# A change to a kernel

A Trainium2 kernel in raw Bass. Each change is traced through the code before it is run; then its result is given, and at the end why.

## The inputs

From the reference program:

~~~python
kernel_name = 'mk_perceiver_d2_seqx_r8_da69f1'
~~~

The reference program's inputs, by name, type and shape:

~~~text
x: float32 [2, 128, 128]
ctx_1024: float32 [2, 2048, 128]
mask_Bx1xSxS2_ff0: float32 [2, 1, 128, 2048]
L0_xattn_wq: float32 [128, 16, 8]
L0_xattn_wk: float32 [128, 16, 8]
L0_xattn_wv: float32 [128, 16, 8]
L0_xattn_wo: float32 [16, 8, 128]
L0_attn_W_dq: float32 [64, 128]
L0_attn_W_uq: float32 [128, 64]
L0_attn_W_dkv: float32 [64, 128]
L0_attn_W_uk: float32 [128, 64]
L0_attn_W_uv: float32 [128, 64]
L0_attn_W_o: float32 [128, 128]
L0_ffn_W: float32 [8, 128, 128]
L0_ffn_b: float32 [8, 128]
L0_ffn_logits: float32 [8]
L0_ffn_u: float32 [8]
L1_xattn_Wq: float32 [128, 128]
L1_xattn_Wk: float32 [128, 128]
L1_xattn_Wv: float32 [128, 128]
L1_xattn_Wo: float32 [128, 128]
L1_xattn_bo: float32 [128]
L1_attn_attn_w: float32 [384, 128]
L1_attn_attn_b: float32 [384]
L1_attn_out_w: float32 [128, 128]
L1_attn_out_b: float32 [128]
L1_ffn_router_weight: float32 [16, 128]
L1_ffn_e_bias: float32 [16]
L1_ffn_gate_w: float32 [16, 64, 128]
L1_ffn_up_w: float32 [16, 64, 128]
L1_ffn_down_w: float32 [16, 128, 64]
L1_ffn_sh_gate_w: float32 [128, 128]
L1_ffn_sh_up_w: float32 [128, 128]
L1_ffn_sh_down_w: float32 [128, 128]
~~~

## The kernel

This version passes the check below. Parts that the changes do not touch are left out, as marked.

~~~python
from contextlib import ExitStack
import numpy as np
import concourse.bass as bass
from concourse import mybir
F32 = mybir.dt.float32
BF16 = mybir.dt.bfloat16
U16 = mybir.dt.uint16
U32 = mybir.dt.uint32
I32 = mybir.dt.int32
ALU = mybir.AluOpType
ACT = mybir.ActivationFunctionType
AX = mybir.AxisListType
P = 128
B = 2
H = 16
HD = P // H
SK = 2048
NP = H // 2
NN = NP * B
KB = SK // P
PARTS = 3
SLOTS = [(0, 0), (0, 1), (0, 2), (1, 0), (1, 1), (2, 0)]
K_TIMES = [sum(kp == part for kp, _ in SLOTS) for part in range(PARTS)]
K_LOADS = 2 * PARTS
K_BASE = [sum(K_TIMES[:part]) * HD for part in range(PARTS)]
HR = len(SLOTS) * HD
HOFF = 64
VW = HD + 1
# ... lines 29 to 39 stand in the diff
E = 16
FB = E * 64 // P
FB1 = FB + 1
GROUPS = 4
SCALE = float(HD) ** -0.5
# ... lines 45 to 48 left out
PK_A = dict(x=0, wk0=256, ident=384, wq0=512, wv0=640, wo0=768)
PK_A1_W = 512
PK_A_W = 896
PK_B = dict(w_oT=0, w_uv=128, w_uk=192, wk1=256, wv1=384, wq1=512, wo1=640, aq=768, ak=896, av=1024,
            aoT=1152, router=1280, hsel=1296, qsel=1300, sel_o=1304, bq=1322, bk=1323,
# ... lines 54 to 56 left out
PK_C = dict(w_dq=0, w_uqT=128, w_dkv=256)
PK_C_W = 384
PK_R = dict(u=0, logits=8, bo1=16, bv=144, bout=272, ebias=400, ones=416)
PK_R_W = 544
PK_M = dict(gate=0, up=1152, down=2304)
# ... lines 62 to 68 left out
def perceiver_kernel(nc, packA, packB, packC, packR, packM, ffnW, ffnb, mask, ctxT, selq_d, rep_d, cm_d, out):
    with ExitStack() as ctx:
# ... lines 71 to 73 left out
        def S(name):
            if name not in sems:
                sems[name] = ctx.enter_context(nc.semaphore(name))
            return sems[name]
        bank = ctx.enter_context(nc.psum_tensor("bank", [P, 8, 512], F32))
        kfirst = nc.dram_tensor("k_first_rows", (2 * HD, PARTS, SK), BF16, kind="Internal").ap()
        kscr = nc.dram_tensor("k_scratch", (2, B, PARTS, H, HD, SK), BF16, kind="Internal").ap()
# ... lines 81 to 87 left out
        selq = sb("selq", [P, 2 * PARTS * P], BF16)
# ... lines 89 to 95 left out
        q_rows = sb("q_rows", [P, NP, B * P], BF16)
        q_rest = sb("q_rest", [P, B * P])
        q_parts = sb("q_parts", [P, PARTS, B * P], BF16)
# ... lines 99 to 115 left out
        xn = sb("xn", [P, B, P])
        xnT = sb("xnT", [P, B * P])
# ... lines 118 to 127 left out
        bq_s = sb("bq_s", [P, 1])
# ... lines 129 to 143 left out
        wsel = sb("wsel", [P, P])
        bsel = sb("bsel", [P, P])
        biases = sb("biases", [P, 3, P])
# ... lines 147 to 165 left out
        comb_parts = sb("comb_parts", [P, B, PARTS, E], BF16)
        combT = sb("combT", [PARTS * E, B * P], BF16)
# ... lines 168 to 172 left out
        def B_(k, w=P):
            return wB[:, PK_B[k]:PK_B[k] + w]
# ... lines 175 to 178 left out
        ident = A_("ident")
        ones_row = R_("ones")
        sel_o = B_("sel_o", 18)
        WK = [A_("wk0"), B_("wk1")]
        WV = [A_("wv0"), B_("wv1")]
        WQ = [A_("wq0"), B_("wq1")]
        WO = [A_("wo0"), B_("wo1")]
        def heads_ps(b):
            return bank[:, 6 + b, 256:256 + H * 9].rearrange("p (h c) -> p h c", c=9)
        x_out = bank[:, 6, P:2 * P]
# ... lines 189 to 195 stand in the diff
            bs = HALVES.get(ph, (0, 1))
            return slice(bs[0], bs[-1] + 1)
        def x_before(l, n):
            return len(X_UNIT) * l + sum(u < n for u in X_UNIT)
# ... lines 200 to 208 left out
        def load_head(eng, l, p, b, u, a):
            for kp in range(PARTS):
# ... lines 211 to 215 left out
        def first_head(eng, a):
            for kp in range(PARTS):
# ... lines 218 to 223 left out
        def _(sp):
# ... lines 225 to 228 left out
            sp.dma_start(selq[:, :].bitcast(U16), selq_d).then_inc(S("in_selq"), 16)
# ... lines 230 to 234 left out
            def store_k(l, b, half):
                sp.wait_ge(S("k_low"), 8 * l + 4 * b + 2 * half + 2)
                t = half * SK // 2
                for kp in range(PARTS):
# ... lines 239 to 243 left out
            def cross_k(l, n):
                if n % NP == (l == 0 and n < NP):
                    sp.wait_ge(S(f"k_stored{n // NP}"), 16 * 2 * PARTS * (l + 1))
# ... lines 247 to 266 left out
            sp.dma_start(biases[:, :, :].rearrange("p k d -> p (k d)"),
                         packR[0:1, PK_R["bo1"]:PK_R["bo1"] + 3 * P].to_broadcast([P, 3 * P])).then_inc(S("in_bias"), 16)
# ... lines 269 to 275 left out
            sp.dma_start(wsel[:, :], ffnW[bass.ds(idx, 1), :, :]).then_inc(S("in_sel"), 16)
            sp.dma_start(bsel[:, :], ffnb[bass.ds(idx, 1), :].to_broadcast([P, P])).then_inc(S("in_sel"), 16)
# ... lines 278 to 290 left out
        def _(pool):
# ... lines 292 to 295 left out
            def norm(ph):
                r = span(ph)
                pool.wait_ge(S("norm_var"), norms(ph))
                pool.tensor_tensor(y0[:, r], ve[:, r], mhalf[:, r], ALU.pow).then_inc(S("norm_y0"), 1)
# ... lines 300 to 304 left out
            def expand_q(l, b):
                pool.wait_ge(S("q_s"), 2 * l + b + 1)
                pool.tensor_tensor(qexp[:, b, :, :], q_s[:, b, :].unsqueeze(1).to_broadcast([P, 4, P]),
                                   B_("hsel", 4).unsqueeze(2).to_broadcast([P, 4, P]), ALU.mult) \
                    .then_inc(S("qexp"), 1)
            def bias_v(b):
                pool.wait_ge(S("v32"), 2 + b + 1)
                pool.wait_ge(S("in_bias"), 16)
                v = v32[:, b, :, 0:HD]
                pool.tensor_tensor(v, v, biases[:, 1, :].rearrange("p (h d) -> p h d", h=H), ALU.add) \
                    .then_inc(S("v_biased"), 1)
            def prep_k(l, c):
                pool.wait_ge(S("k_mid"), 4 * l + c + 1)
# ... lines 318 to 323 stand in the diff
                pool.wait_ge(S("k_staged"), 4 * l + i + 1)
                pool.wait_ge(S("k_low"), 8 * l + 4 + i)
                if l and i == 0:
                    pool.wait_ge(S("k_stored1"), 16 * 2 * PARTS)
                pool.tensor_copy(kparts[:, 0, cols], s_sb[:, i, :]).then_inc(S("k_pool"), 1)
                pool.wait_ge(S("k_pool"), done + 1)
                pool.tensor_tensor(k_rest[i][:, :], s_sb[:, i, :], kparts[:, 0, cols], ALU.subtract) \
# ... lines 331 to 334 left out
                pool.tensor_tensor(kparts[:, 2, cols], k_rest[i][:, :], kparts[:, 1, cols], ALU.subtract) \
                    .then_inc(S("k_low"), 1)
            def cross(l):
# ... lines 338 to 340 left out
                for n in range(NN):
# ... lines 342 to 348 left out
                    pool.tensor_tensor(m3[:, :, HR + 1], negm[n % 2][:, :], m3[:, :, HR], ALU.subtract) \
# ... lines 350 to 356 left out
                    if n == 11:
                        norm(("n1a", "n4a")[l])
# ... lines 359 to 361 left out
            norm("n0")
            pool.wait_ge(S("in_A"), 16)
            pool.tensor_copy(ident_b[:, :], ident).then_inc(S("idents"), 1)
# ... lines 365 to 367 left out
            cross(0)
            for c in range(4):
                prep_k(1, c)
# ... lines 371 to 378 stand in the diff
            expand_q(1, 1)
            bias_v(1)
            norm("n5")
            for f in range(2):
                pool.wait_ge(S("f_inner"), f + 1)
                pool.wait_ge(S("f_weight"), 1)
                pool.tensor_tensor(f_h[:, f, :], f_h[:, f, :], f_c[:, f, :], ALU.mult).then_inc(S("f_scaled"), 1)
        @block.scalar
        def _(act):
            act.dma_start(wR[:, :], packR).then_inc(S("in_R"), 16)
            chain = [0]
            def link(ins):
                chain[0] += 1
                ins.then_inc(S("act_link"), 1)
                act.wait_ge(S("act_link"), chain[0])
            def copy(dst, src, scale=1.0):
                return act.activation(dst, src, ACT.Copy, scale=scale)
            def prep_k(l, c):
                act.wait_ge(S("k_proj"), 4 * l + c + 1)
                if l and c == 0:
                    act.wait_ge(S("k_stored0"), 16 * 2 * PARTS)
                copy(kparts[:, 0, c * 512:(c + 1) * 512], bank[:, k_bank(l, c), :]).then_inc(S("k_high"), 1)
            def stage_k(l, i):
                act.wait_ge(S("k_ramp"), 4 * l + i + 1)
                copy(s_sb[:, i, :], bank[:, EARLY_BANK[l][i], :]).then_inc(S("k_staged"), 1)
            def prep_v(l, c):
                act.wait_ge(S("v_proj"), 8 * l + c + 1)
                copy(v_all[l][:, c // 4, c % 4 * 4:c % 4 * 4 + 4, :, 0:HD],
                     bank[:, V_BANK[l][c], :].rearrange("p (k h d) -> p k h d", k=4, h=H)).then_inc(S("v_copied"), 1)
            def norm(ph, src=bank[:, 0, 0:256]):
                act.wait_ge(S("norm_xnTp"), turns(ph))
                r = span(ph)
                copy(xnT[:, r.start * P:r.stop * P], src, -0.5).then_inc(S("norm_xnT"), 1)
            def half_q(l, b, src):
                if l:
                    act.wait_ge(S("bq_s"), 1)
                    return act.activation(q_s[:, b, :], src, ACT.Identity, bias=bq_s[:, :], scale=SCALE)
                return copy(q_s[:, b, :], src, SCALE)
            def half_k(l, b, src):
                if l:
                    return act.activation(k_s[:, b, :], src, ACT.Identity, bias=B_("bk", 1))
                return copy(k_s[:, b, :], src)
            def half_v(l, b, src):
                act.wait_ge(S("v32_ones"), b + 1)
                return copy(v32[:, b, :, 0:HD], src.rearrange("p (h d) -> p h d", d=HD))
            def query(l):
                act.wait_ge(S("q_proj"), l + 1)
                copy(q_parts[:, 0, :], bank[:, 1, 0:256], SCALE).then_inc(S("q_high"), 1)
            def put_rows(l, k):
# ... lines 428 to 433 stand in the diff
                    act.wait_ge(S("qe_rows"), g0 + n + 1)
                    copy(q_exp[n % 2][:, :], bank[:, 6, 0:P]).then_inc(S("qe_put"), 1)
                def take_o(n):
                    act.wait_ge(S("pv_done"), 4 * (g0 + n + 1))
                    copy(o_sb[n % 2][:, :], bank[:, 7, 0:P]).then_inc(S("o_taken"), 1)
# ... lines 439 to 443 left out
                def take_x(n):
                    act.wait_ge(S("x_made"), x_before(l, n) + 1)
                    if n == 9:
                        copy(oT[:, 0:P], x_out).then_inc(S("x_taken"), 1)
                    elif n == 12:
                        copy(xnT[:, 0:P], x_out, -0.5).then_inc(S("x_taken"), 1)
                    elif n == 13:
                        half_q(l, 0, x_out).then_inc(S("q_s"), 1)
                    elif n == 14:
# ... lines 453 to 455 left out
                def fold(step):
                    act.wait_ge(S("fold_p"), step)
                    if step == 1:
                        copy(v_eff[:, :], bank[0:64, 7, P:2 * P])
                        copy(w_gT[:, :], bank[:, 7, 2 * P:3 * P])
                        copy(w_g[:, :], bank[:, 7, 3 * P:4 * P]).then_inc(S("fold_c"), 1)
                    elif step == 2:
                        copy(k_effT[:, :], bank[0:64, 6, P:2 * P])
                        copy(wv_eff[:, :], bank[:, 6, 2 * P:3 * P]).then_inc(S("fold_c"), 1)
# ... lines 465 to 480 stand in the diff
                for n in range(NN):
                    for j in range(8):
                        exp_unit(n, j)
# ... lines 484 to 494 left out
            def self_attention(l):
                def exp_fill(b):
                    act.wait_ge(S("s_neg"), 2 * l + b + 1)
                    act.activation(e_fill[:, b, :].rearrange("p (g j) -> p g j", g=4),
                                   s_max_of(b), ACT.Exp,
                                   bias=B_("fill", 1)).then_inc(S("e_fill"), 1)
# ... lines 501 to 503 left out
                def flat(b):
                    act.wait_ge(S("pv_self"), 8 * l + 4 * b + 4)
                    copy(o_flat[:, b, :], bank[:, PV_BANK[b], :]).then_inc(S("o_flat2"), 1)
                act.wait_ge(S("oT_p"), l + 1)
                copy(oT[:, P:2 * P], bank[:, 4, 0:P]).then_inc(S("oT"), 1)
                if l == 0:
                    prep_v(1, 0)
                norm(("n1b", "n4b")[l], bank[:, 4, P:2 * P])
# ... lines 512 to 517 left out
                copy(s_row[:, 0, :, :].rearrange("p j q -> p (j q)"), bank[:, S_BANK[0][3], :]).then_inc(S("s_row"), 1)
# ... lines 519 to 527 left out
                if l == 0:
                    prep_v(1, 1)
                if l:
                    for b in range(B):
                        act.wait_ge(S("attT_p"), b + 1)
                        copy(attT[:, b * P:(b + 1) * P], bank[:, (3, 6)[b], 0:P]).then_inc(S("attT"), 1)
# ... lines 534 to 540 left out
            norm("n0")
            prep_k(0, 3)
            query(0)
            for i in range(4):
                stage_k(0, i)
            prep_v(0, 0)
# ... lines 547 to 551 left out
            first_head(act, 1)
            for k in range(2):
                put_rows(0, k)
            for c in range(1, V_EARLY[0]):
# ... lines 556 to 570 stand in the diff
            act.wait_ge(S("r_logits"), 1)
            act.activation(r_e[:, :, :], bank[:, 1, 0:2 * E].rearrange("p (b e) -> p b e", b=B),
                           ACT.Exp, scale=-1.0).then_inc(S("r_exp"), 1)
            def silu(f):
# ... lines 575 to 579 left out
            copy(combT[:, :], bank[0:PARTS * E, 3, 0:256]).then_inc(S("combT"), 1)
            silu(8)
            act.wait_ge(S("rep_done"), 1)
            copy(f_c[:, 0:2, :], bank[:, r_bank(0), :].rearrange("p (i t) -> p i t", i=2)).then_inc(S("f_weight"), 1)
        @block.vector
        def _(dve):
            chain = [0]
            def link(ins):
                chain[0] += 1
                ins.then_inc(S("dve_link"), 1)
                dve.wait_ge(S("dve_link"), chain[0])
# ... lines 591 to 599 left out
            def stats(b):
                link(V.bn_stats(st[:, b, :], x[:, b, :]))
                link(V.bn_aggr(mv[:, b, :], st[:, b, :]))
            def variance(ph):
                r = span(ph)
                V.tensor_scalar(ve[:, r], mv[:, r, 1], EPS, None, ALU.add).then_inc(S("norm_var"), 1)
            def rows(ph):
                bs, r = HALVES.get(ph, (0, 1)), span(ph)
                dve.wait_ge(S("norm_y0"), norms(ph))
                for b in bs:
                    last = V.scalar_tensor_tensor(yt[:, b:b + 1], y0[:, b:b + 1], ve[:, b:b + 1], y0[:, b:b + 1],
                                                  ALU.mult, ALU.mult)
                link(last)
                link(V.scalar_tensor_tensor(rstd[:, r], yt[:, r], -3.0, y0[:, r], ALU.add, ALU.mult))
                for b in bs:
                    V.tensor_scalar(xn[:, b, :], x[:, b, :], mv[:, b, 0:1], rstd[:, b:b + 1],
                                    ALU.subtract, ALU.mult).then_inc(S("norm_xn"), 1)
            def norm(ph, before=None):
                for b in range(B):
                    last = V.bn_stats(st[:, b, :], x[:, b, :])
                link(last)
                for b in range(B):
                    last = V.bn_aggr(mv[:, b, :], st[:, b, :])
                link(last)
                variance(ph)
                if before:
                    before()
                rows(ph)
            def add_out(l, b, src):
                link(V.tensor_tensor(x[:, b, :], src, x[:, b, :], ALU.add))
            def expand_k(l, b):
                dve.wait_ge(S("k_s"), 2 * l + b + 1)
                V.tensor_tensor(kexp[:, b, :, :], k_s[:, b, :].unsqueeze(1).to_broadcast([P, 4, P]),
                                B_("hsel", 4).unsqueeze(2).to_broadcast([P, 4, P]), ALU.mult).then_inc(S("kexp"), 1)
            def divide(l, b):
# ... lines 635 to 637 left out
                V.tensor_tensor(onorm[:, b, :].rearrange("p (h d) -> p h d", h=H), heads_ps(b)[:, :, 0:HD],
                                o_rec[:, b, :].unsqueeze(2).to_broadcast([P, H, HD]), ALU.mult) \
                    .then_inc(S("o_div"), 1)
            def prep_k(l, c):
                k = 4 * l + c
                cols = slice(c * 512, (c + 1) * 512)
                dve.wait_ge(S("k_high"), k + 1)
                V.tensor_tensor(k_rest[c][:, :], bank[:, k_bank(l, c), :], kparts[:, 0, cols], ALU.subtract) \
                    .then_inc(S("k_rest1"), 1)
# ... lines 647 to 657 stand in the diff
                link(V.tensor_scalar(gum[:, 36:44], gum[:, 16:24], gum[:, 33:34], None, ALU.subtract))
                dve.wait_ge(S("gum_ln"), 1)
                link(V.tensor_tensor(gum[:, 44:52], gum[:, 36:44], gum[:, 8:16], ALU.subtract))
                link(V.max(gum[:, 52:60], gum[:, 44:52]))
                V.max_index(gidx[:, :], gum[:, 52:60], gum[:, 44:52]).then_inc(S("idx"), 1)
            def put_rows(l, k):
                dve.wait_ge(S("q_placed"), l + 1)
                V.tensor_copy(q_rows[:, 2 * k:2 * k + 2, :],
                              bank[:, Q_BANK[k], :].rearrange("p (i q) -> p i q", i=2)).then_inc(S("q_rows2"), 1)
            def cross(l):
# ... lines 668 to 672 left out
                def negate(n):
                    dve.wait_ge(S("max_done"), 4 * (g0 + n + 1))
                    if g0 + n >= 2:
                        dve.wait_ge(S("m_rows"), g0 + n - 1)
# ... lines 677 to 684 stand in the diff
                for w in range(2):
                    maxima(1, w)
                for n in range(NN):
                    if n + 1 < NN:
                        maxima(n + 1, 2)
                        maxima(n + 1, 3)
                    elif l == 0:
                        prep_k(1, 1)
                        prep_k(1, 2)
                    if n + 1 < NN:
# ... lines 695 to 700 stand in the diff
                        dve.wait_ge(S("x_made"), x_before(l, n) + 1)
                        V.tensor_tensor(x[:, 0, :], x_out, x[:, 0, :], ALU.add).then_inc(S("x_taken"), 1)
                        dve.wait_ge(S("x_taken"), 3 * l + 2)
                        stats(0)
                        variance(("n1a", "n4a")[l])
                    elif n == 11:
                        rows(("n1a", "n4a")[l])
                    elif n == 14:
# ... lines 709 to 712 left out
                    elif l == 0:
                        prep_k(1, 0 if n + 1 < NN else 3)
                divide(l, 1)
            def self_attention(l, within=None):
                def s_max(b, i):
# ... lines 718 to 724 left out
                    if l and i:
                        link(last)
                        last = V.tensor_scalar(s_max_of(b), s_max_of(b), B_("nfill", 1), None, ALU.min)
                    if i:
                        last.then_inc(S("s_neg"), 1)
                def finish(b):
                    if l:
# ... lines 732 to 735 left out
                        link(V.tensor_tensor(o_fill[:, b, :, :], suf,
                                             e_fill[:, b, :].unsqueeze(2).to_broadcast([P, H, VW]), ALU.mult))
                    dve.wait_ge(S("o_back"), 2 * l + b + 1)
                    o = bank[:, BACK_BANK[b], :].rearrange("p (h w) -> p h w", w=VP)
                    if l:
                        link(V.tensor_tensor(o_fill[:, b, :, :], o_fill[:, b, :, :], o[:, :, 0:VW], ALU.add))
                        o = o_fill[:, b, :, :]
                    link(V.reciprocal(s_rec[:, b, :], o[:, :, HD]))
                    V.tensor_tensor(att[:, b, :].rearrange("p (h d) -> p h d", h=H), o[:, :, 0:HD],
                                    s_rec[:, b, :].unsqueeze(2).to_broadcast([P, H, HD]), ALU.mult) \
                        .then_inc(S("att"), 1)
                ph = ("n1b", "n4b")[l]
# ... lines 748 to 750 left out
                stats(1)
                variance(ph)
                rows(ph)
# ... lines 754 to 759 left out
                if within:
                    dve.wait_ge(S("norm_xn"), rows_of(ph, 1))
                    within()
                dve.wait_ge(S("pv_self"), 8 * l + 4)
                V.tensor_copy(o_flat[:, 0, :], bank[:, PV_BANK[0], :]).then_inc(S("o_flat"), 1)
                finish(0)
                dve.wait_ge(S("att"), 2 * l + 1)
# ... lines 767 to 777 stand in the diff
                        link(V.tensor_tensor(x[:, b, :], bank[:, PV_BANK[b], 0:P], x[:, b, :], ALU.add))
                        stats(b)
            dve.wait_ge(S("in_R"), 16)
            link(V.tensor_reduce(gum[:, 34:35], R_("logits", 8), AX.X, ALU.max))
            V.tensor_scalar(gum[:, 16:24], R_("logits", 8), gum[:, 34:35], None, ALU.subtract) \
                .then_inc(S("gum_shift"), 1)
            def gum_sum():
                dve.wait_ge(S("gum_exp"), 1)
                V.tensor_reduce(gum[:, 32:33], gum[:, 24:32], AX.X, ALU.add).then_inc(S("gum_sum"), 1)
            dve.wait_ge(S("in_A"), 16)
            norm("n0", gum_sum)
            for c in range(4):
                prep_k(0, c)
            query(0)
            dve.wait_ge(S("in_mask0"), 16)
            V.tensor_scalar(s_sb[:, 4:8, :].rearrange("p w n -> p (w n)"), mask_s[:, 0, :], 0.0, None, ALU.not_equal,
                            ALU.add, accum_out=flag_f[:, 0:1])
# ... lines 795 to 798 left out
            for k in range(2, 4):
                put_rows(0, k)
            cross(0)
            def add_bias(bias, ready):
# ... lines 803 to 818 stand in the diff
            rows("n5")
            dve.wait_ge(S("r_exp"), 1)
            link(V.tensor_scalar(r_e[:, :, :], r_e[:, :, :], 1.0, None, ALU.add))
            link(V.reciprocal(r_sc[:, :, :], r_e[:, :, :]))
            V.tensor_tensor(r_scb[:, :, :], r_sc[:, :, :],
                            bank[:, 1, 64:64 + E].unsqueeze(1).to_broadcast([P, B, E]), ALU.add).then_inc(S("r_biased"), 1)
            dve.wait_ge(S("r_biased"), 1)
            g4 = r_scb[:, :, :].rearrange("p b (g k) -> p (b g) k", k=4)
            V.tensor_tensor(r_six[:, :, 0:3], g4[:, :, 0:3], g4[:, :, 1:4], ALU.add)
            V.tensor_tensor(r_six[:, :, 3:5], g4[:, :, 0:2], g4[:, :, 2:4], ALU.add)
            link(V.tensor_tensor(r_six[:, :, 5:6], g4[:, :, 0:1], g4[:, :, 3:4], ALU.add))
# ... lines 830 to 837 left out
            for b in range(B):
                last = V.scalar_tensor_tensor(r_msk[:, b, :].rearrange("p (g k) -> p g k", k=4),
                                              r_mr[:, b, 0:4].unsqueeze(2).to_broadcast([P, GROUPS, 4]), BIGHALF,
                                              r_scb[:, b, :].rearrange("p (g k) -> p g k", k=4), ALU.is_ge, ALU.mult)
            link(last)
            link(V.tensor_scalar(r_msk[:, :, :], r_msk[:, :, :], 0.0, None, ALU.add))
# ... lines 844 to 850 left out
            link(V.scalar_tensor_tensor(r_mr2[:, :, :], r_mr2[:, :, :], BIGHALF, r_sc[:, :, :], ALU.is_ge, ALU.mult))
            link(V.tensor_reduce(r_sum[:, :], r_mr2[:, :, :], AX.X, ALU.add))
            link(V.tensor_scalar(r_sum[:, :], r_sum[:, :], 1e-20, None, ALU.add))
            link(V.reciprocal(r_sum[:, :], r_sum[:, :]))
            link(V.scalar_tensor_tensor(comb[:, :, :], r_sum[:, :].unsqueeze(2).to_broadcast([P, B, E]), ROUTED_SCALE,
                                        r_mr2[:, :, :], ALU.mult, ALU.mult))
            link(V.tensor_copy(comb_parts[:, :, 0, :], comb[:, :, :]))
            link(V.tensor_tensor(comb_rest[:, :, :], comb[:, :, :], comb_parts[:, :, 0, :], ALU.subtract))
            link(V.tensor_copy(comb_parts[:, :, 1, :], comb_rest[:, :, :]))
            V.tensor_tensor(comb_parts[:, :, 2, :], comb_rest[:, :, :], comb_parts[:, :, 1, :], ALU.subtract) \
                .then_inc(S("comb"), 1)
            for f in range(FB1):
                dve.wait_ge(S("f_silu"), f + 1)
                V.tensor_tensor(f_h[:, f, :], f_t[:, f, :], bank[:, f_bank(f), 256:512], ALU.mult) \
                    .then_inc(S("f_inner"), 1)
            for f in range(2, FB):
                dve.wait_ge(S("f_inner"), f + 1)
                dve.wait_ge(S("rep_done"), f // 2 + 1)
                V.tensor_tensor(f_h[:, f, :], f_h[:, f, :],
                                bank[:, r_bank(f // 2), f % 2 * 256:(f % 2 + 1) * 256], ALU.mult).then_inc(S("f_scaled2"), 1)
            for b in range(B):
                dve.wait_ge(S("down_done"), 1)
                V.tensor_tensor(x[:, b, :], bank[:, b, 0:P], x[:, b, :], ALU.add).then_inc(S("y_ready"), 1)
        @block.tensor
        def _(pe):
            T = nc.tensor
            def mm(out_, lhsT, rhs, start=True, stop=True, **kw):
                return T.matmul(out_, lhsT=lhsT, rhs=rhs, start=start, stop=stop, **kw)
            def keep_clock(o, n):
                for _ in range(n):
                    mm(bank[:, o, :], ident_b[:, :], selq[:, 0:512])
# ... lines 882 to 885 left out
            def early_k(l, i):
# ... lines 887 to 890 left out
                elif i >= 2:
                    pe.wait_ge(S("k_staged"), 4 + i - 1)
                mm(bank[:, EARLY_BANK[l][i], :], WK[l], ctxT_s[:, (4 + i) * 512:(5 + i) * 512]).then_inc(S("k_ramp"), 1)
            def v_tile(out_, l, t):
                return mm(out_, ctxT_s[:, t * P:(t + 1) * P], WV[l])
            def prep_v(l, c):
                used = [i for i in range(c) if V_BANK[l][i] == V_BANK[l][c]]
                if used:
                    pe.wait_ge(S("v_copied"), 8 * l + used[-1] + 1)
                for i in range(4):
                    last = v_tile(bank[:, V_BANK[l][c], i * P:(i + 1) * P], l, 4 * c + i)
                last.then_inc(S("v_proj"), 1)
            def transpose_xn(ph):
                keep_clock(*KEEP_NORM[ph])
                for b in range(B):
                    pe.wait_ge(S("norm_xn"), rows_of(ph, b))
                    last = T.transpose(bank[:, 0, b * P:(b + 1) * P], xn[:, b, :], ident)
                last.then_inc(S("norm_xnTp"), 1)
            def norm(ph):
                transpose_xn(ph)
                pe.wait_ge(S("norm_xnT"), turns(ph))
            def group(g):
                return slice(32 * g, 32 * g + 32)
            def mask(b, t, groups):
                for c in range(4):
                    for g in groups:
                        mm(bank[group(c), S_BANK[b][g], :].rearrange("p (j k) -> p j k", j=4),
                           ident_b[group(g), group(g)], cm[group(g), t, c, :].unsqueeze(1).to_broadcast([32, 4, P]),
# ... lines 919 to 926 stand in the diff
                        for g in range(4):
                            r = slice(32 * g, 32 * g + 32)
                            o = (i * PARTS + s) * P
                            last = mm(bank[:, Q_BANK[g], i * 256:(i + 1) * 256], selq[r, o:o + P],
                                      q_parts[r, s, :], start=(s == 0), stop=(s == PARTS - 1))
                last.then_inc(S("q_placed"), 1)
            def cross(l, masked):
                g0 = NN * l
                def wait_x(n):
                    taken = [u for u in X_UNIT if u < n]
                    if l or taken:
                        pe.wait_ge(S("x_taken"), 3 * l + sum(u in (9, 10, 12) for u in taken))
# ... lines 939 to 942 left out
                def make_x(n):
                    wq, wk, wv = weights_self(l)
                    if n == 9:
                        pe.wait_ge(S("o_div"), 2 * l + 1)
                        last = T.transpose(x_out, onorm[:, 0, :], ident)
                    elif n == 10:
                        last = mm(x_out, oT[:, 0:P], WO[l])
                    elif n == 12:
                        pe.wait_ge(S("norm_xn"), rows_of(("n1a", "n4a")[l], 0))
                        last = T.transpose(x_out, xn[:, 0, :], ident)
                    elif n == 13:
                        last = mm(x_out, wq, xnT[:, 0:P])
                    elif n == 14:
                        last = mm(x_out, wk, xnT[:, 0:P])
                    else:
                        last = mm(x_out, xnT[:, 0:P], wv)
                    last.then_inc(S("x_made"), 1)
                def fold(step):
                    if step == 1:
                        pe.wait_ge(S("in_C"), 32)
                        pe.wait_ge(S("v_copied"), 7)
                        mm(bank[0:64, 7, P:2 * P], B_("w_uv", 64), B_("w_oT"))
                        mm(bank[:, 7, 2 * P:3 * P], C_("w_uqT"), C_("w_dq"))
                        last = mm(bank[:, 7, 3 * P:4 * P], C_("w_dq"), C_("w_uqT"))
                    elif step == 2:
                        pe.wait_ge(S("fold_c"), 1)
                        mm(bank[0:64, 6, P:2 * P], B_("w_uk", 64), w_gT[:, :])
# ... lines 970 to 992 left out
                def a_head(n, w, a):
                    rows, keys = slice(a * HOFF, (a + 1) * HOFF), slice(w * 512, (w + 1) * 512)
                    o = bank[:, 2 * (w % 2) + a, :]
                    last = mm(o, q_rows[rows, n % NP, (n // NP) * P:(n // NP + 1) * P], kpair[n % U][rows, keys],
                              stop=not masked)
                    if masked:
                        last = mm(o, ident, mask_s[:, n // NP, keys], start=False)
                    return last
                def b_unit(n, j):
                    k, a = j // 2, j % 2
                    rows = slice(a * HOFF, (a + 1) * HOFF)
                    if j == 0:
                        pe.wait_ge(S("qe_put"), g0 + n + 1)
                    if n == 0 and j < 2:
                        pe.wait_ge(S("v_copied"), 8 * (l + 1))
                    if 8 * (g0 + n) + j >= 2:
                        pe.wait_ge(S("exp_done"), 8 * (g0 + n) + j - 1)
                    for t in range(4):
                        c = 4 * k + t
                        o = bank[:, 4 + j % 2, t * P:(t + 1) * P]
                        last = mm(o, kpair[n % U][rows, c * P:(c + 1) * P], q_exp[n % 2][rows, :], stop=not masked)
                        if masked:
                            last = mm(o, mask_s[:, n // NP, c * P:(c + 1) * P], ident, start=False)
# ... lines 1016 to 1029 left out
                def heads(n):
                    if g0 + n == 0:
                        pe.wait_ge(S("in_B"), 16)
                    pe.wait_ge(S("o_taken"), g0 + n + 1)
# ... lines 1034 to 1049 stand in the diff
                for n in range(NN):
                    for k in range(4):
                        an, aw = (n + 1, 2 + k) if k < 2 else (n + 2, k - 2)
                        if k == 3 and n + 1 < NN:
# ... lines 1054 to 1073 left out
                        elif n:
# ... lines 1075 to 1082 left out
            def self_attention(l):
                wq, wk, wv = weights_self(l)
                ph = ("n1b", "n4b")[l]
# ... lines 1086 to 1109 left out
                def subtract(b):
# ... lines 1111 to 1129 left out
                T.transpose(bank[:, 4, 0:P], onorm[:, 1, :], ident).then_inc(S("oT_p"), 1)
# ... lines 1131 to 1139 left out
                pe.wait_ge(S("norm_xn"), rows_of(ph, 1))
                T.transpose(bank[:, 4, P:2 * P], xn[:, 1, :], ident).then_inc(S("norm_xnTp"), 1)
                keep_clock(6, 2)
                pe.wait_ge(S("norm_xnT"), turns(ph))
                mm(bank[:, 4, 0:P], wk, xnT[:, P:2 * P])
                mm(bank[:, 5, 0:P], wq, xnT[:, P:2 * P]).then_inc(S("k_self"), 1)
                mm(bank[:, 6, 0:P], xnT[:, P:2 * P], wv).then_inc(S("v_self"), 1)
# ... lines 1147 to 1150 left out
                if l == 0:
                    pe.wait_ge(S("v_copied"), 8 + 1)
# ... lines 1153 to 1158 left out
                subtract(0)
# ... lines 1160 to 1164 left out
                subtract(1)
# ... lines 1166 to 1168 left out
                if l:
                    pe.wait_ge(S("v_biased"), 2)
                    w = H * VW
                    for b in range(B):
                        last = mm(bank[:, SUF_BANK, b * w:(b + 1) * w].rearrange("p (h c) -> p h c", c=VW),
                                  B_("upper"), v32[:, b, :, 0:VW])
                    last.then_inc(S("suf"), 1)
                back(0)
                keep_clock(7, 2)
                back(1)
                if l == 0:
                    prep_v(1, 1)
                else:
                    keep_clock(7, 4)
                    for b in range(B):
                        pe.wait_ge(S("att"), 3 + b)
                        T.transpose(bank[:, (3, 6)[b], 0:P], att[:, b, :], ident).then_inc(S("attT_p"), 1)
                        keep_clock(7, 2)
                        pe.wait_ge(S("attT"), b + 1)
                        mm(bank[:, PV_BANK[b], 0:P], attT[:, b * P:(b + 1) * P], B_("aoT")).then_inc(S("att_out"), 1)
# ... lines 1189 to 1191 left out
            pe.wait_ge(S("in_A"), 16)
            for c in range(3):
                prep_k(0, c)
            transpose_xn("n0")
# ... lines 1196 to 1202 stand in the diff
                pe.wait_ge(S("k_staged"), c + 1)
                prep_v(0, c)
            pe.wait_ge(S("q_split"), 1)
            pe.wait_ge(S("k_rest1"), 4)
            pe.wait_ge(S("in_selq"), 16)
            place_q()
            pe.wait_ge(S("k_staged"), 4)
            prep_v(0, 2)
# ... lines 1211 to 1215 left out
            prep_v(0, 3)
            pe.wait_ge(S("flag"), 1)
            entries = pe.value_load(flag_i[0:1, 0:1], min_val=0, max_val=P * B * SK)
            with pe.If(entries > 0):
                cross(0, True)
            with pe.Else():
# ... lines 1222 to 1246 stand in the diff
            keep_clock(7, 2)
            pe.wait_ge(S("norm_xnT"), turns("n5"))
            for b in range(B):
                mm(bank[:, 1, b * E:(b + 1) * E], xnT[:, b * P:(b + 1) * P], B_("router", E))
            mm(bank[:, 1, 64:64 + E], ones_row, R_("ebias", E)).then_inc(S("r_logits"), 1)
            pe.wait_ge(S("in_M"), 48)
            def inner(f):
                if f == 4:
                    pe.wait_ge(S("r_biased"), 1)
                elif f == 8:
                    pe.wait_ge(S("f_inner"), 2)
                o = bank[:, f_bank(f), :]
                for k, c in (("gate", 0), ("up", 256)):
                    w = wM[:, PK_M[k] + f * P:PK_M[k] + (f + 1) * P]
                    last = mm(o[:, c:c + 256], w, xnT[:, :])
# ... lines 1262 to 1268 left out
            def down(f, first, final):
# ... lines 1270 to 1273 left out
                elif f < FB:
# ... lines 1275 to 1285 left out
            for b in range(B):
                last = mm(bank[0:PARTS * E, 3, b * P:(b + 1) * P], comb_parts[:, b, :, :].rearrange("p s e -> p (s e)"),
# ... lines 1288 to 1297 left out
def constants():
    one = np.uint16(0x3F80)
    selq = np.zeros((P, 2, PARTS, P), np.uint16)
# ... lines 1301 to 1324 left out
def kernel(**inp):
# ... lines 1326 to 1328 left out
    cm, fill, upper, selq, sel_o, hsel, qsel, rep = constants()
    x = f["x"]
    ident = np.eye(P, dtype=np.float32)
# ... lines 1332 to 1336 left out
    bq, bk, bv = (ab[:, i].reshape(P) for i in range(3))
# ... lines 1338 to 1361 left out
~~~

## The check

Each version is built for the chip and then run in the instruction-level simulator with its race detector on. The run must end, and the outputs must be finite and agree with the reference within bounds. A version can fail by a data race, a semaphore race, a deadlock, NaN or inf, wrong values, a read of memory that it has not written, or a refusal by the build. The simulator fills memory that was never written with NaN and refuses most reads of bytes that still belong to an earlier tile. The race detector takes semaphore waits and drains, with what follows from them, as order. Queue order serves between TensorE's matmuls and transposes, except in the row-tile case below; on another engine it does not order a compute instruction's write after an earlier compute instruction's read, whatever the distance. It also counts as data races, when nothing orders them, two engines on one PSUM bank and 32-partition quadrant, reads included; two matmuls from different row tiles of one tiling mode into one bank and quadrant; and two Pool instructions in which different Q7 cores both read or both write the same 16 partitions, the cores being counted from each operand's start partition. A wait on an engine's compute instruction covers its earlier compute instructions. Most reads of SBUF or PSUM bytes last written under another tensor's name are refused, padding included.

## Change 1, to the kernel above

~~~diff
--- before.py
+++ after.py
@@ -29,11 +29,11 @@
 VP = 32
 Q_BANK = (0, 1, 4, 5)
 WARM = 36
-NORMS = ("n0", "n1a", "n1b", "n2", "n3", "n4a", "n4b", "n5")
-HALVES = dict(n1a=(0,), n1b=(1,), n4a=(0,), n4b=(1,))
-KEEP_NORM = dict(n0=(7, 0), n2=(5, 0), n3=(5, 8), n5=(7, 15))
+NORMS = ("n0", "n1a", "n1b", "n2a", "n2b", "n3a", "n3b", "n4a", "n4b", "n5")
+HALVES = dict(n1a=(0,), n1b=(1,), n2a=(0,), n2b=(1,), n3a=(0,), n3b=(1,), n4a=(0,), n4b=(1,))
+KEEP_NORM = dict(n0=(7, 0), n5=(7, 15))
 EARLY_BANK = ((2, 3, 6, 7), (2, 3, 2, 3))
-V_BANK = ((2, 3, 6, 2, 4, 5, 7, 4), (7, 3, 7, 6, 4, 5, 7, 4))
+V_BANK = ((2, 3, 6, 2, 4, 5, 7, 4), (7, 3, 7, 6, 4, 5, 4, 5))
 V_EARLY = (4, 4)
 K_LATE = (1, 4)
 U = 4
@@ -189,7 +189,7 @@
         def norms(ph):
             return NORMS.index(ph) + 1
         def turns(ph):
-            return sum(HALVES.get(p) != (0,) for p in NORMS[:NORMS.index(ph) + 1])
+            return sum(p not in ("n1a", "n4a") for p in NORMS[:NORMS.index(ph) + 1])
         def rows_of(ph, b):
             return sum(len(HALVES.get(p, (0, 1))) for p in NORMS[:NORMS.index(ph)]) + HALVES.get(ph, (0, 1)).index(b) + 1
         def span(ph):
@@ -318,6 +318,15 @@
                 cols = slice(c * 512, (c + 1) * 512)
                 pool.tensor_tensor(kparts[:, 2, cols], k_rest[c][:, :], kparts[:, 1, cols], ALU.subtract) \
                     .then_inc(S("k_low"), 1)
+            def split_q():
+                q = slice(P, 2 * P)
+                pool.wait_ge(S("q_full"), 2)
+                pool.tensor_tensor(q_rest[:, q], q_rest[:, q], q_parts[:, 0, q], ALU.subtract).then_inc(S("q_pool"), 1)
+                pool.wait_ge(S("q_pool"), 1)
+                pool.tensor_copy(q_parts[:, 1, q], q_rest[:, q]).then_inc(S("q_pool"), 1)
+                pool.wait_ge(S("q_pool"), 2)
+                pool.tensor_tensor(q_parts[:, 2, q], q_rest[:, q], q_parts[:, 1, q], ALU.subtract) \
+                    .then_inc(S("q_split2"), 1)
             def split_k(l, i):
                 cols = slice((4 + i) * 512, (5 + i) * 512)
                 done = 3 * (4 * l + i)
@@ -371,8 +380,9 @@
             clear_v(1)
             norm("n1b")
             expand_q(0, 1)
-            norm("n2")
-            norm("n3")
+            for ph in ("n2a", "n2b", "n3a", "n3b"):
+                norm(ph)
+            split_q()
             cross(1)
             bias_v(0)
             norm("n4b")
@@ -428,6 +438,10 @@
                 act.wait_ge(S("q_placed"), l + 1)
                 copy(q_rows[:, 2 * k:2 * k + 2, :], bank[:, Q_BANK[k], :].rearrange("p (i q) -> p i q", i=2)) \
                     .then_inc(S("q_rows"), 1)
+            def half_rows(b, k, o):
+                act.wait_ge(S("q_placed"), 2 + b + k)
+                copy(q_rows[:, 4 * k:4 * k + 4, b * P:(b + 1) * P].rearrange("p (g i) q -> p g i q", g=2),
+                     bank[:, o:o + 2, 0:2 * P].rearrange("p g (i q) -> p g i q", i=2)).then_inc(S("q_rows"), 1)
             def cross(l):
                 g0 = NN * l
                 def put_qe(n):
@@ -465,16 +479,19 @@
                     else:
                         copy(wk_eff[:, :], x_out).then_inc(S("fold_c"), 1)
                 k1_after = {(14, 7): 0, (15, 2): 1, (15, 4): 2, (15, 6): 3}
-                if l:
-                    for k in range(2):
-                        put_rows(l, k)
-                else:
+                if l == 0:
                     act.wait_ge(S("gum_sum"), 1)
                     act.activation(gum[:, 33:34], gum[:, 32:33], ACT.Ln).then_inc(S("gum_lse"), 1)
                     act.wait_ge(S("gum_lse"), 1)
                     act.activation(gum[:, 62:63], gum[:, 33:34], ACT.Exp, scale=-1.0)
                 for c in range(V_EARLY[l], 8):
                     prep_v(l, c)
+                    if l and c == 4:
+                        act.wait_ge(S("q_proj"), 3)
+                        copy(q_parts[:, 0, P:2 * P], bank[:, 5, 0:P], SCALE).then_inc(S("q_full"), 1)
+                        copy(q_rest[:, P:2 * P], bank[:, 5, 0:P], SCALE).then_inc(S("q_full"), 1)
+                    elif l and c > 5:
+                        half_rows(1, c - 6, 6)
                 put_qe(0)
                 if l == 0:
                     fold(1)
@@ -556,15 +573,19 @@
                 prep_v(0, c)
             cross(0)
             self_attention(0)
-            for c in range(2, 4):
-                prep_v(1, c)
-            for i in range(2):
-                stage_k(1, i)
-            norm("n2")
-            for i in range(2, 4):
-                stage_k(1, i)
-            norm("n3")
-            query(1)
+            stage_k(1, 0)
+            norm("n2a", bank[:, 0, 0:P])
+            stage_k(1, 1)
+            prep_v(1, 2)
+            norm("n2b", bank[:, 0, P:2 * P])
+            prep_v(1, 3)
+            norm("n3a", bank[:, 0, 0:P])
+            act.wait_ge(S("q_proj"), 2)
+            copy(q_parts[:, 0, 0:P], bank[:, 1, 0:P], SCALE).then_inc(S("q_high"), 1)
+            stage_k(1, 2)
+            half_rows(0, 0, 0)
+            stage_k(1, 3)
+            norm("n3b", bank[:, 6, 0:P])
             cross(1)
             self_attention(1)
             norm("n5")
@@ -647,11 +668,12 @@
                 dve.wait_ge(S("k_rest1"), k + 1)
                 V.tensor_copy(kparts[:, 1, cols], k_rest[c][:, :]).then_inc(S("k_mid"), 1)
             def query(l):
+                q = slice(0, P if l else 2 * P)
                 dve.wait_ge(S("q_high"), l + 1)
-                link(V.scalar_tensor_tensor(q_rest[:, :], bank[:, 1, 0:256], SCALE, q_parts[:, 0, :],
+                link(V.scalar_tensor_tensor(q_rest[:, q], bank[:, 1, q], SCALE, q_parts[:, 0, q],
                                             ALU.mult, ALU.subtract))
-                link(V.tensor_copy(q_parts[:, 1, :], q_rest[:, :]))
-                V.tensor_tensor(q_parts[:, 2, :], q_rest[:, :], q_parts[:, 1, :], ALU.subtract) \
+                link(V.tensor_copy(q_parts[:, 1, q], q_rest[:, q]))
+                V.tensor_tensor(q_parts[:, 2, q], q_rest[:, q], q_parts[:, 1, q], ALU.subtract) \
                     .then_inc(S("q_split"), 1)
             def choose():
                 dve.wait_ge(S("gum_lse"), 1)
@@ -677,8 +699,9 @@
                     V.tensor_reduce(negm[n % 2][:, :], mx[n % 2][:, :, :].rearrange("p w a -> p a w"), AX.X, ALU.max,
                                     negate=True).then_inc(S("neg_done"), 1)
                 if l:
-                    for k in range(2, 4):
-                        put_rows(l, k)
+                    dve.wait_ge(S("q_placed"), 2)
+                    V.tensor_copy(q_rows[:, 4:8, 0:P].rearrange("p (g i) q -> p g i q", g=2),
+                                  bank[:, 4:6, 0:2 * P].rearrange("p g (i q) -> p g i q", i=2)).then_inc(S("q_rows2"), 1)
                 for w in range(4):
                     maxima(0, w)
                 negate(0)
@@ -695,6 +718,9 @@
                         negate(n + 1)
                     if l == 0 and n == 2:
                         choose()
+                    if l and n == 4:
+                        add_bias(biases[:, 0, :], lambda: dve.wait_ge(S("in_bias"), 16))
+                        V.tensor_scalar(bq_s[:, :], B_("bq", 1), SCALE, None, ALU.mult).then_inc(S("bq_s"), 1)
                     if n == 8:
                         divide(l, 0)
                     elif n == 10:
@@ -767,11 +793,14 @@
                 if l == 0:
                     link(V.tensor_tensor(x[:, 0, :], att[:, 0, :], x[:, 0, :], ALU.add))
                     stats(0)
+                    variance("n2a")
                 finish(1)
                 dve.wait_ge(S("att"), 2 * l + 2)
                 if l == 0:
+                    rows("n2a")
                     link(V.tensor_tensor(x[:, 1, :], att[:, 1, :], x[:, 1, :], ALU.add))
                     stats(1)
+                    variance("n2b")
                 else:
                     for b in range(B):
                         dve.wait_ge(S("att_out"), b + 1)
@@ -803,16 +832,24 @@
                 ready()
                 link(V.tensor_tensor(x[:, :, :], x[:, :, :], bias.unsqueeze(1).to_broadcast([P, B, P]), ALU.add))
             self_attention(0)
-            variance("n2")
-            rows("n2")
-            dve.wait_ge(S("norm_xn"), rows_of("n2", 1))
-            add_bias(bsel[:, :], lambda: dve.wait_ge(S("in_sel"), 32))
-            dve.wait_ge(S("ff_out"), 1)
-            link(V.tensor_tensor(x[:, :, :], bank[:, 1, 0:256].rearrange("p (b d) -> p b d", b=B), x[:, :, :], ALU.add))
-            norm("n3")
+            def add_choice(ph, b):
+                dve.wait_ge(S("norm_xn"), rows_of(ph, b))
+                link(V.tensor_tensor(x[:, b, :], x[:, b, :], bsel[:, :], ALU.add))
+            def add_ff(b):
+                dve.wait_ge(S("ff_out"), b + 1)
+                link(V.tensor_tensor(x[:, b, :], bank[:, (1, 4)[b], 0:P], x[:, b, :], ALU.add))
+                stats(b)
+                variance(("n3a", "n3b")[b])
+            dve.wait_ge(S("in_sel"), 32)
+            add_choice("n2a", 0)
+            add_ff(0)
+            rows("n2b")
+            add_choice("n2b", 1)
+            rows("n3a")
+            add_ff(1)
             query(1)
-            add_bias(biases[:, 0, :], lambda: dve.wait_ge(S("in_bias"), 16))
-            V.tensor_scalar(bq_s[:, :], B_("bq", 1), SCALE, None, ALU.mult).then_inc(S("bq_s"), 1)
+            rows("n3b")
+            dve.wait_ge(S("norm_xn"), rows_of("n3b", 1))
             cross(1)
             self_attention(1, lambda: add_bias(biases[:, 2, :], lambda: None))
             variance("n5")
@@ -919,8 +956,27 @@
                            stop=False)
             def weights_self(l):
                 return (B_("aq"), B_("ak"), B_("av")) if l else (w_g[:, :], wk_eff[:, :], wv_eff[:, :])
-            def query(l):
-                mm(bank[:, 1, 0:256], WQ[l], xnT[:, :]).then_inc(S("q_proj"), 1)
+            def query():
+                mm(bank[:, 1, 0:256], WQ[0], xnT[:, :]).then_inc(S("q_proj"), 1)
+            def half_query(b, o):
+                pe.wait_ge(S("norm_xnT"), turns(("n3a", "n3b")[b]))
+                mm(bank[:, o, 0:P], WQ[1], xnT[:, b * P:(b + 1) * P]).then_inc(S("q_proj"), 1)
+            def half_turn(ph, out_):
+                b = HALVES[ph][0]
+                pe.wait_ge(S("norm_xn"), rows_of(ph, b))
+                T.transpose(out_, xn[:, b, :], ident).then_inc(S("norm_xnTp"), 1)
+            def half_ff(ph, b, o):
+                pe.wait_ge(S("norm_xnT"), turns(ph))
+                mm(bank[:, o, 0:P], xnT[:, b * P:(b + 1) * P], wsel[:, :]).then_inc(S("ff_out"), 1)
+            def half_place(b, groups, o):
+                for i in range(2):
+                    for s in range(PARTS):
+                        for g in groups:
+                            r = slice(32 * g, 32 * g + 32)
+                            c = (i * PARTS + s) * P
+                            last = mm(bank[:, o[g % len(o)], i * P:(i + 1) * P], selq[r, c:c + P],
+                                      q_parts[r, s, b * P:(b + 1) * P], start=(s == 0), stop=(s == PARTS - 1))
+                last.then_inc(S("q_placed"), 1)
             def place_q():
                 for i in range(2):
                     for s in range(PARTS):
@@ -1034,16 +1090,31 @@
                     mm(heads_ps(n // NP)[:, n % NP * 2:n % NP * 2 + 2, :], o_sb[n % 2][:, :], sel_o) \
                         .then_inc(S("o_heads"), 1)
                 k1_at = {(14, 3): 0, (15, 0): 1, (15, 1): 2, (15, 2): 3}
-                keep_clock(7, 4 * l)
-                pe.wait_ge(S("q_rows"), 2 * (l + 1))
-                pe.wait_ge(S("q_rows2"), 2 * (l + 1))
-                pe.wait_ge(S("v_copied"), 8 * l + V_EARLY[l])
+                pe.wait_ge(S("q_rows"), 2 + l)
+                pe.wait_ge(S("q_rows2"), 2 + l)
+                if l == 0:
+                    pe.wait_ge(S("v_copied"), V_EARLY[0])
                 for i, (n, w) in enumerate([(0, 0), (0, 1), (0, 2), (0, 3), (1, 0), (1, 1)]):
+                    if l and i == 1:
+                        pe.wait_ge(S("k_staged"), 8)
                     a_ready(n, w)
                     a_head(n, w, 0)
                     a_head(n, w, 1).then_inc(S("a_done"), 1)
+                    if l and i == 1:
+                        half_query(1, 5)
+                    elif l and i == 2:
+                        pe.wait_ge(S("q_full"), 2)
+                    elif l and i == 3:
+                        pe.wait_ge(S("q_split2"), 1)
+                        pe.wait_ge(S("v_copied"), 8 + 4)
+                        half_place(1, (0, 1), (6, 7))
+                    elif l and i == 4:
+                        pe.wait_ge(S("q_rows"), 4)
+                        half_place(1, (2, 3), (6, 7))
                     if 1 <= i < 5:
                         prep_v(l, V_EARLY[l] + i - 1)
+                if l:
+                    pe.wait_ge(S("q_rows"), 5)
                 put_exp(0)
                 if l == 0:
                     fold(1)
@@ -1196,7 +1267,7 @@
             prep_k(0, 3)
             pe.wait_ge(S("norm_xnT"), turns("n0"))
             pe.wait_ge(S("in_A2"), 16)
-            query(0)
+            query()
             for i in range(4):
                 early_k(0, i)
             for c in range(2):
@@ -1222,25 +1293,27 @@
                 cross(0, False)
             self_attention(0)
             pe.wait_ge(S("att"), 2)
-            for c in range(2, 4):
-                prep_v(1, c)
             pe.wait_ge(S("v_copied"), 8 + 2)
             for i in range(2):
                 early_k(1, i)
-            norm("n2")
+            half_turn("n2a", bank[:, 0, 0:P])
+            keep_clock(5, 2)
             pe.wait_ge(S("in_sel"), 32)
-            for b in range(B):
-                last = mm(bank[:, 1, b * P:(b + 1) * P], xnT[:, b * P:(b + 1) * P], wsel[:, :])
-            last.then_inc(S("ff_out"), 1)
+            half_ff("n2a", 0, 1)
+            for c in range(2, 4):
+                prep_v(1, c)
+            half_turn("n2b", bank[:, 0, P:2 * P])
+            keep_clock(5, 2)
+            half_ff("n2b", 1, 4)
+            half_turn("n3a", bank[:, 0, 0:P])
+            keep_clock(5, 2)
+            half_query(0, 1)
             for i in range(2, 4):
                 early_k(1, i)
-            norm("n3")
-            query(1)
-            keep_clock(5, 9)
             pe.wait_ge(S("q_split"), 2)
-            pe.wait_ge(S("v_copied"), 8 + 4)
-            pe.wait_ge(S("k_staged"), 4 + 4)
-            place_q()
+            half_place(0, range(4), (0, 1, 4, 5))
+            half_turn("n3b", bank[:, 6, 0:P])
+            keep_clock(7, 2)
             cross(1, False)
             self_attention(1)
             transpose_xn("n5")
~~~

### Trace

1. Hunks in order.
- NORMS, HALVES: n2 and n3 become n2a/n2b and n3a/n3b. KEEP_NORM loses n2 and n3. V_BANK[1][6] and [7] become 4 and 5.
- `turns` excludes only n1a and n4a.
- Pool gains `split_q` (q_rest, q_parts batch 1; q_full, q_pool, q_split2) and four half norms.
- ACT gains `half_rows`, takes batch 1's query from bank 5 inside cross(1), and has a new order before cross(1).
- DVE: `query` is halved for l=1, there is one q_rows2 copy from banks 4:6, the bo1 bias and bq_s move to n==4, variance/rows n2a move into self_attention, and add_choice/add_ff are new.
- PE gains half_query, half_turn, half_ff and half_place, interleaves half_query and half_place in cross(1)'s six first (n, w) steps, and has a new order before cross(1).

2. Norm counters. `norms`: n2a=4, n2b=5, n3a=6, n3b=7, n4a=8. DVE's variances run n2a, n2b (both in self_attention), n3a, n3b, and Pool's loop runs in the same order. `rows_of`: n0 has 2, n1a and n1b one each, so n2a=5, n2b=6, n3a=7, n3b=8. DVE's rows calls run n2a, n2b, n3a, n3b, so these agree. `turns`: n0=1, n1b=2, n2a=3, n2b=4, n3a=5, n3b=6, n4b=7, n5=8. Each has exactly one norm_xnTp and one norm_xnT increment. Counts match.

3. Can DVE overwrite norm state still being read by an earlier DVE instruction? `rows` links its yt and rstd steps; only the xn write is unlinked, and it reads x, mv and rstd. x[:,0] is next written in add_choice("n2a",0), after `dve.wait_ge(S("norm_xn"), rows_of(ph, b))`. stats(0) in add_ff(0) comes after the same wait. For batch 1, add_choice("n2b",1) waits for 6 before touching x or mv. ve[:,0] is rewritten by variance n3a only after Pool's read (norm_y0) and the linked yt step. The reads of n3a and n3b are covered by the wait for rows_of("n3b",1) before cross(1), hence before the bias at n==4.

4. xn across engines. rows("n3a") overwrites xn[:,0], which half_turn n2a reads; add_ff(0) has waited ff_out 1, from a later PE matmul. rows("n3b") overwrites xn[:,1] after ff_out 2. xnT: ACT's n3a copy waits for half_turn n3a, issued after half_ff n2a; TensorE matmuls complete in order, so the read is done. Likewise n3b after half_ff n2b.

5. Banks before cross(1).
- Bank 0: n2b's transpose follows half_ff n2a's wait on norm_xnT 3, so ACT's read is over. n3a's follows norm_xnT 4.
- Bank 1: half_ff n2a writes, DVE add_ff(0) reads. half_query(0,1) waits norm_xnT 5, which descends from rows("n3a") after add_ff(0).
- ACT reads bank 1 for q_high, and DVE reads it only after q_high reaches 2. half_place waits q_split 2.
- Bank 4: add_ff(1) precedes query(1) on DVE, so q_split 2 covers it. Bank 5 held only keep_clock output since PE waited on late DVE and ACT work (att 2, v_copied 10).
- Banks 2 and 3: early_k(1,2) and (1,3) wait k_staged 5 and 6.
- Bank 6: half_turn n3b writes over V chunk 3. ACT's prep_v(1,3) precedes its norm n3a, whose norm_xnT 5 PE awaited. Bank 7's chunk 2 is covered likewise.

6. Queue order as a deadlock question. ACT: stage 0, n2a, stage 1, V2, n2b, V3, n3a, q_high, stage 2, half_rows(0,0), stage 3, n3b. PE: early 0 and 1, turn n2a, ff 0, V2, V3, turn n2b, ff 1, turn n3a, half_query 0, early 2 and 3, half_place 0, turn n3b. DVE: rows n2a, choice 0, ff 0, rows n2b, choice 1, rows n3a, ff 1, query, rows n3b. early_k(1,3) needs stage 1, long done. half_place needs query(1), which needs q_high, before stage 2. Every wait points to something reachable, so no cycle.

7. Placement counts. place_q makes q_placed 1, half_place(0) makes 2, the two batch-1 calls make 3 and 4. `half_rows` waits 2+b+k: 2, 3, 4. q_rows: 2 from layer 0, then 3, 4, 5; PE waits 3, 4, 5. q_rows2: 2, then 3; PE waits 3. Layout: group g goes to q_rows 2g+i. Groups 0,1 in banks 0,1 fill rows 0:4; groups 2,3 in banks 4,5 fill 4:8; batch 1 uses banks 6,7 twice with k=0,1. Shapes [P,2,2,128] match on both sides.

8. Row tiles. half_place(1,(0,1),(6,7)) puts group 0 in bank 6 and group 1 in bank 7; the next call puts groups 2 and 3 there, different row tiles in the same banks. `pe.wait_ge(S("q_rows"), 4)` follows ACT's copy, which waited q_placed 3 on the last matmul of the first call. That is a real order. Within a bank, i=0 finishes its three parts before i=1's start, so clearing bits loses nothing.

9. Cross(1) by hand.
- i=0: banks 0,1, after q_rows 3.
- i=1: k_staged 8 frees banks 2,3. half_query(1,5) writes bank 5 after q_rows2 3, then V4 goes to bank 4.
- ACT: V4, then q_proj 3 (1+1+1), two copies raise q_full to 2.
- i=2: q_full 2, then V5 into bank 5, so ACT's reads are done.
- i=3: q_split2, v_copied 12, half_place into 6,7, then V6 into bank 4 after v_copied 13.
- ACT: V6, half_rows(1,0), q_rows 4.
- i=4: half_place, then V7 into bank 5 after v_copied 14. ACT: V7, half_rows(1,1), q_rows 5.
- PE awaits 5 before put_exp touches bank 6. b_unit's banks 4 and 5 wait v_copied 16.
No cycle here.

10. Could Pool's split_q stall something i=0..1 needs? It waits for q_full, after i=1. The place of split_k(1,·) in Pool is not printed, but it handles chunks 4..7, batch 1 of the context, needed only from n=8. Batch 0's prep_k(1,c) precedes. a_ready's body is left out; heads 0 and 1 use batch 0 keys. Pool's three steps each wait on q_pool, the in-place subtraction is elementwise, and all operands are SBUF.

11. Values. Batch 1's rest is SCALE times bank minus its bf16 part, the same split. The bias bo1 enters x at n==4, after n3 statistics and before x_out's add at n==10. bq_s is awaited at n==13. `add_bias` is defined before cross(1) runs. Early heads read only q_rows columns 0:P; batch 1 starts at n=8, after q_rows 5.

12. Weighing. No fault was found in the printed lines. The riskiest new access is the second half_place over banks 6 and 7, closed by the q_rows 4 wait. Left-out code (a_ready, early Pool cross lines) is the remaining risk. The forecast is a pass.

Verdict before the run: it passes the check (chance of passing: 86 in 100).

### Result

The version passed the check. It also gave the right result on a Trainium2 chip.

## Why change 1 passed

A near version failed with a data race:

~~~text
PsumBankConflict: PSUM bank conflict (core 0): PE WRITE(bank) and the earlier PE WRITE(bank) both use PSUM bank 0, partitions 0-31, and nothing orders them: the earlier instruction is PE instruction #1512 and engine PE is only synchronized with PE instructions through #1505. PSUM collision: two Tensor Engine matmuls from different row tiles (stationary operands at SBUF partitions 0 and 32, tiling mode 32x128) write the same PSUM bank quadrant (partitions 0-127 and 0-127) without ordering. The PE array runs different row tiles of one tiling mode concurrently; on trn2 this is NRT error 1004 (PSUM_COLLISION) at 4 or more fp32 columns per matmul and silently wrong sums at 1-2 columns.
[cut]
~~~

From that version to this one (the hunks that bear on the fault; 3 others are left out):

~~~diff
--- before.py
+++ after.py
@@ -440,7 +440,7 @@
                     .then_inc(S("q_rows"), 1)
             def half_rows(b, k, o):
-                act.wait_ge(S("q_placed"), b + 2)
-                copy(q_rows[:, 4 * k:4 * k + 4, b * P:(b + 1) * P],
-                     bank[:, o, :].rearrange("p (i q) -> p i q", i=4)).then_inc(S("q_rows"), 1)
+                act.wait_ge(S("q_placed"), 2 + b + k)
+                copy(q_rows[:, 4 * k:4 * k + 4, b * P:(b + 1) * P].rearrange("p (g i) q -> p g i q", g=2),
+                     bank[:, o:o + 2, 0:2 * P].rearrange("p g (i q) -> p g i q", i=2)).then_inc(S("q_rows"), 1)
             def cross(l):
                 g0 = NN * l
@@ -970,13 +969,12 @@
                 pe.wait_ge(S("norm_xnT"), turns(ph))
                 mm(bank[:, o, 0:P], xnT[:, b * P:(b + 1) * P], wsel[:, :]).then_inc(S("ff_out"), 1)
-            def half_place(b, banks):
+            def half_place(b, groups, o):
                 for i in range(2):
-                    for pair in ((0, 2), (1, 3)):
-                        for s in range(PARTS):
-                            for g in pair:
-                                r = slice(32 * g, 32 * g + 32)
-                                o, c = (i * PARTS + s) * P, (2 * g + i) % 4 * P
-                                last = mm(bank[:, banks[g // 2], c:c + P], selq[r, o:o + P],
-                                          q_parts[r, s, b * P:(b + 1) * P], start=(s == 0), stop=(s == PARTS - 1))
+                    for s in range(PARTS):
+                        for g in groups:
+                            r = slice(32 * g, 32 * g + 32)
+                            c = (i * PARTS + s) * P
+                            last = mm(bank[:, o[g % len(o)], i * P:(i + 1) * P], selq[r, c:c + P],
+                                      q_parts[r, s, b * P:(b + 1) * P], start=(s == 0), stop=(s == PARTS - 1))
                 last.then_inc(S("q_placed"), 1)
             def place_q():
@@ -1110,5 +1108,8 @@
                         pe.wait_ge(S("q_split2"), 1)
                         pe.wait_ge(S("v_copied"), 8 + 4)
-                        half_place(1, (7, 6))
+                        half_place(1, (0, 1), (6, 7))
+                    elif l and i == 4:
+                        pe.wait_ge(S("q_rows"), 4)
+                        half_place(1, (2, 3), (6, 7))
                     if 1 <= i < 5:
                         prep_v(l, V_EARLY[l] + i - 1)
@@ -1311,7 +1312,7 @@
                 early_k(1, i)
             pe.wait_ge(S("q_split"), 2)
-            half_place(0, (0, 1))
-            half_turn("n3b", bank[:, 4, P:2 * P])
-            keep_clock(5, 2)
+            half_place(0, range(4), (0, 1, 4, 5))
+            half_turn("n3b", bank[:, 6, 0:P])
+            keep_clock(7, 2)
             cross(1, False)
             self_attention(1)
~~~

The easiest place to break was the PSUM banks of `half_place`. Its stationary operand `selq[r, c:c + P]` starts at partition 32*g, so each group g is a different row tile. The PSUM page and the message both give the rule for different row tiles of one tiling mode that write one PSUM bank and quadrant.

The passing version keeps concurrent groups apart with `o[g % len(o)]`. Batch 0 uses `(0, 1, 4, 5)`, one bank per group. Batch 1 has only banks 6 and 7, so groups 0,1 go first. `pe.wait_ge(S("q_rows"), 4)` then holds groups 2,3 until ACT's `half_rows(1,0)` has copied the banks. That copy itself waited for q_placed 3, raised by the first call's last matmul.

The near version wrote `banks[g // 2]`. Groups 0 and 1 therefore shared a bank, and the pairs `((0, 2), (1, 3))` only put other matmuls between them. In `half_place(0, (0, 1))`, group 1's first matmul into bank 0 follows group 0's with no wait. The message names bank 0, stationary partitions 0 and 32, mode 32x128, and PE synchronized only through #1505 while the earlier write is #1512. Those two groups are likely the pair. No run of the near version on a chip is shown; the page measured error 1004 for such pairs.

The trace in hindsight. The forecast was right. Step 8 decided it: it asked whether different row tiles meet in banks 6 and 7, and closed that with the q_rows 4 wait through ACT's copy. Step 7 gave batch 0 one bank per group. One detail of step 10 is false: not all three of Pool's `split_q` steps wait on `q_pool`; the first waits on `q_full`, and only the second and third wait on `q_pool`. The order it argues for still holds. Step 5's claim that bank 5 "held only keep_clock output" rests on bank tables that are left out, and step 10 rests on the unprinted `a_ready` and Pool's cross lines; the pass settles both doubts for the checker.

To carry over. When placement matmuls of one tiling mode that start at different 32-partition row tiles and write the same quadrants are repacked into fewer PSUM banks, list the bank of each row tile and require either separate banks or a real wait or an explicit drain between the tiles; spacing in the queue is no order.
